# A change to a kernel

A Trainium2 kernel in Tile for eight cores. Each change is traced through the code before it is run; then its result is given, and at the end why.

## The inputs

From the reference program:

~~~python
kernel_name = 'mk_flamingo_gated_d1_seqx_r4_51d8a4'
~~~

The reference program's inputs, by name, type and shape, before any split over the cores:

~~~text
x: bfloat16 [16, 256, 256]
ctx_1024: bfloat16 [16, 256, 256]
g_xattn: bfloat16 [1]
g_ffn: bfloat16 [1]
L0_xattn_Wq: bfloat16 [256, 256]
L0_xattn_bq: bfloat16 [256]
L0_xattn_Wk: bfloat16 [256, 256]
L0_xattn_bk: bfloat16 [256]
L0_xattn_Wv: bfloat16 [256, 256]
L0_xattn_bv: bfloat16 [256]
L0_ffn_router_kernel_DE: bfloat16 [256, 8]
L0_ffn_kernel_gating_EDF: bfloat16 [8, 256, 512]
L0_ffn_kernel_up_EDF: bfloat16 [8, 256, 512]
L0_ffn_kernel_down_EFD: bfloat16 [8, 512, 256]
~~~

## The kernel

This version passes the check below. Lines that stand in the diff are not repeated here, as marked.

~~~python
import concourse.bass as bass
import concourse.tile as tile
from concourse import mybir
F32 = mybir.dt.float32
BF16 = mybir.dt.bfloat16
AF = mybir.ActivationFunctionType
OP = mybir.AluOpType
AX = mybir.AxisListType
PSUM = bass.MemoryType.PSUM
P = 128
D = 256
H = 16
HD = 16
E = 8
F = 512
C = 128
EPS = 1e-5
def input_shard_spec():
    ax = ("core_a", "core_b", "hbm")
    return {"x": (ax, None, None), "ctx_1024": (ax, None, None)}
def kernel(tc, ins, outs):
    nc = tc.nc
    x, ctx = ins["x"], ins["ctx_1024"]
    out = outs[0]
    from contextlib import ExitStack
    I32 = mybir.dt.int32
    U32 = mybir.dt.uint32
    F16 = mybir.dt.float16
    ET = mybir.EngineType
    with ExitStack() as st:
        const = st.enter_context(tc.tile_pool(name="const", bufs=1))
        wpool = st.enter_context(tc.tile_pool(name="wpool", bufs=1))
        act = st.enter_context(tc.tile_pool(name="act", bufs=1))
        work = st.enter_context(tc.tile_pool(name="work", bufs=2))
        ps_s = st.enter_context(tc.tile_pool(name="ps_s", bufs=2, space=PSUM))
        ps_o = st.enter_context(tc.tile_pool(name="ps_o", bufs=1, space=PSUM))
        ps_m = st.enter_context(tc.tile_pool(name="ps_m", bufs=2, space=PSUM))
        def ctile(pool, shape, dt, name):
            return pool.tile(shape, dt, name=name, tag=name)
        def wtile(shape, dt, name, bufs=2):
            return work.tile(shape, dt, name=name, tag=name, bufs=bufs)
        def psum_m(shape, dt):
            return ps_m.tile(shape, dt, name="pm", tag="m")
        def psum_s(shape, dt=F32):
            return ps_s.tile(shape, dt, name="sc", tag="sc")
        def psum_o(shape=(P, 2, 512)):
            return ps_o.tile(list(shape), F32, name="po", tag="po")
        xt = ctile(act, [P, 2, 2, D], BF16, "xt")
        ct = ctile(act, [P, 2, 2, D], BF16, "ct")
        brow = ctile(const, [2, H, 32], BF16, "brow")
        gt = ctile(const, [P, 2], BF16, "gt")
# ... lines 52 to 77 stand in the diff
            u_ = ctile(wpool, [P, 2, F], BF16, f"wu{e}")
            d_ = ctile(wpool, [P, 4, D], BF16, f"wd{e}")
            nc.sync.dma_start(out=g_[:], in_=ins["L0_ffn_kernel_gating_EDF"][e].rearrange("(k p) f -> p k f", p=P))
            nc.sync.dma_start(out=u_[:], in_=ins["L0_ffn_kernel_up_EDF"][e].rearrange("(k p) f -> p k f", p=P))
            nc.sync.dma_start(out=d_[:], in_=ins["L0_ffn_kernel_down_EFD"][e].rearrange("(k p) d -> p k d", p=P))
# ... lines 83 to 128 stand in the diff
                ev(out=dst[:, :, :, 0:HD], in_=pt[:].rearrange("p k (h i) -> p k h i", h=H))
        def xpose(src, b, dst, ev):
# ... lines 131 to 385 stand in the diff
            cc.remote_dma_broadcast_einops(every[:], mine[:].rearrange("p b j d -> p (b j d)"), remote_sem=recv,
                                           repeat="R p f -> S p R f")
            cc.wait_inc(recv, 16, acquire=[every[:]])
        ov = out.rearrange("(r b) (p j) d -> b p r (j d)", b=2, j=2)
        for b in range(2):
            nc.sync.dma_start(out=ov[b], in_=every[:].rearrange("p r (b f) -> b p r f", b=2)[b])
~~~

## The check

Each version is built for the chip and then run in the instruction-level simulator with its race detector on. The run must end, and the outputs must be finite and agree with the reference within bounds. A version can fail by a data race, a semaphore race, a deadlock, NaN or inf, wrong values, a read of memory that it has not written, or a refusal by the build. The simulator fills memory that was never written with NaN and refuses most reads of bytes that still belong to an earlier tile. Tile gives a tile its slot at its first write; tiles of one tag take their slots in the order in which the code first writes them, while other ready work may be reordered; a deadlock over slots is found when the kernel is built.

## Change 1, to the kernel above

~~~diff
--- before.py
+++ after.py
@@ -52,26 +52,64 @@
         bvb = ctile(const, [P, D], BF16, "bvb")
         wr = ctile(const, [P, 2, E], BF16, "wr")
         w_in = {n: ctile(wpool, [P, 2, D], BF16, "raw" + n) for n in ("Wk", "Wq", "Wv")}
-        nc.vector.memset(brow[:], 0.0)
-        def ldw(n):
-            nc.scalar.dma_start(out=w_in[n][:], in_=ins["L0_xattn_" + n].rearrange("(k p) d -> p k d", p=P))
+        wqp = ctile(wpool, [P, 2, H, 32], BF16, "wqp")
+        wkp = ctile(wpool, [P, 2, H, 32], BF16, "wkp")
+        wvT = ctile(wpool, [P, 2, D], BF16, "wvT")
+        ident = ctile(const, [P, P], BF16, "ident")
+        mhalf = ctile(const, [P, 2], F32, "mhalf")
+        va = ctile(act, [P, 2, 2, H, HD + 1], BF16, "va")
+        tg = ctile(const, [P, 2], F32, "tg")
+        dume = ctile(const, [P, 1], F32, "dume")
+        warm = ctile(const, [P, 512], BF16, "warm")
+        bqk = ctile(const, [P, 4, 2], F32, "bqk")
+        cT = ctile(act, [P, 2, 4, P], BF16, "cT")
+        xnT = ctile(act, [P, 2, 4, P], BF16, "xnT")
+        qT = ctile(act, [P, 2, 4, 2 * P], BF16, "qT")
+        kT = ctile(act, [P, 2, 4, 2 * P], BF16, "kT")
+        x1 = ctile(act, [P, 2, 2, D], F32, "x1")
+        mine = ctile(act, [P, 2, 2, D], BF16, "mine")
+        xb = ctile(act, [P, 2, 2, D], F32, "xb")
+        tbv = ctile(const, [P, D], F32, "tbv")
+        identf = ctile(const, [P, P], F32, "identf")
+        onesf = ctile(const, [P, P], F32, "onesf")
+        tri = ctile(const, [P, P], BF16, "tri")
+        ones = ctile(const, [P, P], BF16, "ones")
+        iotac = ctile(const, [P, C], F16, "iotac")
+        iota8 = ctile(const, [P, E], F32, "iota8")
+        wrc = ctile(const, [P, 2, E], F32, "wrc")
+        wrf = ctile(const, [P, 2, E], F32, "wrf")
+        V, A, T, G = nc.vector, nc.scalar, nc.tensor, nc.gpsimd
+        MS = tc.manual_schedule(engines={ET.PE, ET.Activation, ET.DVE, ET.Pool, ET.SP})
+        MS.__enter__()
+        def ldw(eng, n):
+            eng.dma_start(out=w_in[n][:], in_=ins["L0_xattn_" + n].rearrange("(k p) d -> p k d", p=P))
         def ldx(b):
             nc.sync.dma_start(out=xt[:, b], in_=x[b].rearrange("(p j) d -> p j d", j=2))
         def ldc(b):
             nc.sync.dma_start(out=ct[:, b], in_=ctx[b].rearrange("(p j) d -> p j d", j=2))
+        V.memset(warm[:], 1.0)
+        V.memset(brow[:], 0.0)
+        V.memset(wkp[:], 0.0)
+        V.memset(wqp[:], 0.0)
+        V.memset(dume[:], 0.0)
         ldx(0)
-        ldw("Wk")
+        ldw(A, "Wk")
         ldc(0)
-        ldw("Wq")
+        ldw(A, "Wq")
+        G.memset(ident[:], 0.0)
+        G.affine_select(out=ident[:], in_=ident[:], compare_op=OP.not_equal, fill=1.0, base=0,
+                        pattern=[[-1, P]], channel_multiplier=1)
+        G.memset(mhalf[:], -0.5)
         nc.sync.dma_start(out=brow[0:1, :, 0:HD], in_=ins["L0_xattn_bq"].rearrange("(o h i) -> o h i", o=1, h=H))
         nc.sync.dma_start(out=brow[1:2, :, 0:HD], in_=ins["L0_xattn_bk"].rearrange("(o h i) -> o h i", o=1, h=H))
-        ldw("Wv")
+        A.activation(dume[:], dume[:], AF.Exp)
+        ldw(nc.sync, "Wv")
         nc.sync.dma_start(out=gt[:, 0:1], in_=ins["g_xattn"][:].partition_broadcast(P))
         ldx(1)
         ldc(1)
         nc.sync.dma_start(out=bvb[:], in_=ins["L0_xattn_bv"][:].partition_broadcast(P))
+        nc.sync.dma_start(out=wr[:], in_=ins["L0_ffn_router_kernel_DE"].rearrange("(k p) e -> p k e", p=P))
         nc.sync.dma_start(out=gt[:, 1:2], in_=ins["g_ffn"][:].partition_broadcast(P))
-        nc.sync.dma_start(out=wr[:], in_=ins["L0_ffn_router_kernel_DE"].rearrange("(k p) e -> p k e", p=P))
         wg, wu, wd = [], [], []
         for e in range(E):
             g_ = ctile(wpool, [P, 2, F], BF16, f"wg{e}")
@@ -83,46 +121,33 @@
             wg.append(g_)
             wu.append(u_)
             wd.append(d_)
-        wqp = ctile(wpool, [P, 2, H, 32], BF16, "wqp")
-        wkp = ctile(wpool, [P, 2, H, 32], BF16, "wkp")
-        wvT = ctile(wpool, [P, 2, D], BF16, "wvT")
-        nc.vector.memset(wkp[:], 0.0)
-        nc.vector.memset(wqp[:], 0.0)
-        dume = ctile(const, [P, 1], F32, "dume")
-        nc.vector.memset(dume[:], 0.0)
-        nc.scalar.activation(dume[:], dume[:], AF.Exp)
-        ident = ctile(const, [P, P], BF16, "ident")
-        nc.gpsimd.memset(ident[:], 0.0)
-        nc.gpsimd.affine_select(out=ident[:], in_=ident[:], compare_op=OP.not_equal, fill=1.0, base=0,
-                                pattern=[[-1, P]], channel_multiplier=1)
-        mhalf = ctile(const, [P, 2], F32, "mhalf")
-        nc.gpsimd.memset(mhalf[:], -0.5)
-        va = ctile(act, [P, 2, 2, H, HD + 1], BF16, "va")
-        nc.gpsimd.memset(va[:, :, :, :, HD:HD + 1], 1.0)
-        tg = ctile(const, [P, 2], F32, "tg")
-        def layernorm(srcs, tagp):
+        def vcopy(out, in_):
+            V.tensor_copy(out=out, in_=in_)
+        def acopy(out, in_):
+            A.copy(out=out, in_=in_)
+        def ln_stats(srcs, tagp):
             n = len(srcs)
             mv = wtile([P, n, 2], F32, "mv" + tagp)
             bs = wtile([P, n, 6], F32, "bs" + tagp)
             for i, s in enumerate(srcs):
-                nc.vector.bn_stats(out=bs[:, i], in_=s)
-                nc.vector.bn_aggr(out=mv[:, i, :], in_=bs[:, i])
+                V.bn_stats(out=bs[:, i], in_=s)
+            for i, s in enumerate(srcs):
+                V.bn_aggr(out=mv[:, i, :], in_=bs[:, i])
             ve = wtile([P, n], F32, "ve" + tagp)
-            nc.vector.tensor_scalar(out=ve[:], in0=mv[:, :, 1], scalar1=EPS, scalar2=None, op0=OP.add)
+            V.tensor_scalar(out=ve[:], in0=mv[:, :, 1], scalar1=EPS, scalar2=None, op0=OP.add)
             rs = wtile([P, n], F32, "rs" + tagp)
-            nc.gpsimd.tensor_tensor(out=rs[:], in0=ve[:], in1=mhalf[:, 0:n], op=OP.pow)
+            G.tensor_tensor(out=rs[:], in0=ve[:], in1=mhalf[:, 0:n], op=OP.pow)
             return mv, rs
-        bqk = ctile(const, [P, 4, 2], F32, "bqk")
-        cT = ctile(act, [P, 2, 4, P], BF16, "cT")
-        xnT = ctile(act, [P, 2, 4, P], BF16, "xnT")
-        qT = ctile(act, [P, 2, 4, 2 * P], BF16, "qT")
-        kT = ctile(act, [P, 2, 4, 2 * P], BF16, "kT")
+        def ln_apply(dst, srcs, mv, rs):
+            for j, s in enumerate(srcs):
+                V.tensor_scalar(out=dst[:, j], in0=s, scalar1=mv[:, j, 0:1], scalar2=rs[:, j:j + 1],
+                                op0=OP.subtract, op1=OP.mult)
         def w_transposes(n, dst, ev):
             pt = psum_m([P, 2, D], BF16)
             for dk in range(2):
                 for ek in range(2):
-                    nc.tensor.transpose(out=pt[:, dk, ek * P:(ek + 1) * P],
-                                        in_=w_in[n][:, ek, dk * P:(dk + 1) * P], identity=ident[:])
+                    T.transpose(out=pt[:, dk, ek * P:(ek + 1) * P], in_=w_in[n][:, ek, dk * P:(dk + 1) * P],
+                                identity=ident[:])
             if n == "Wv":
                 ev(out=dst[:], in_=pt[:])
             else:
@@ -131,255 +156,314 @@
             pt = psum_m([P, 2, 2, P], BF16)
             for j in range(2):
                 for dk in range(2):
-                    nc.tensor.transpose(out=pt[:, dk, j], in_=src[:, j, dk * P:(dk + 1) * P], identity=ident[:])
+                    T.transpose(out=pt[:, dk, j], in_=src[:, j, dk * P:(dk + 1) * P], identity=ident[:])
             ev(out=dst[:, :, 2 * b:2 * b + 2], in_=pt[:])
-        def proj(b, dst, wp, src, bi, alloc, ng, engs):
-            for g0 in range(0, 4, ng):
-                pp = alloc([P, ng, 2 * P], F32)
-                for gg in range(ng):
-                    g = g0 + gg
-                    for dk in range(2):
-                        nc.tensor.matmul(pp[:, gg], lhsT=wp[:, dk, 4 * g:4 * g + 4].rearrange("p h i -> p (h i)"),
-                                         rhs=src[:, dk, 2 * b:2 * b + 2].rearrange("p j t -> p (j t)"),
-                                         start=(dk == 0), stop=(dk == 1))
-                for gg in range(ng):
-                    g = g0 + gg
-                    if engs[g] == "v":
-                        nc.vector.tensor_scalar(out=dst[:, b, g], in0=pp[:, gg], scalar1=bqk[:, g, bi:bi + 1],
-                                                scalar2=None, op0=OP.add)
-                    else:
-                        nc.scalar.activation(dst[:, b, g], pp[:, gg], AF.Identity, bias=bqk[:, g, bi:bi + 1])
-        def ln1(b):
-            mv, rs = layernorm([xt[:, b, j] for j in range(2)], "1")
-            xn = wtile([P, 2, D], BF16, "xn")
-            for j in range(2):
-                nc.vector.tensor_scalar(out=xn[:, j], in0=xt[:, b, j], scalar1=mv[:, j, 0:1],
-                                        scalar2=rs[:, j:j + 1], op0=OP.subtract, op1=OP.mult)
-            return xn
+        def proj(b, dst, wp, src, bi, alloc, g0, ng, engs):
+            pp = alloc([P, ng, 2 * P], F32)
+            for gg in range(ng):
+                g = g0 + gg
+                for dk in range(2):
+                    T.matmul(pp[:, gg], lhsT=wp[:, dk, 4 * g:4 * g + 4].rearrange("p h i -> p (h i)"),
+                             rhs=src[:, dk, 2 * b:2 * b + 2].rearrange("p j t -> p (j t)"),
+                             start=(dk == 0), stop=(dk == 1))
+            for gg in range(ng):
+                g = g0 + gg
+                if engs[gg] == "v":
+                    V.tensor_scalar(out=dst[:, b, g], in0=pp[:, gg], scalar1=bqk[:, g, bi:bi + 1],
+                                    scalar2=None, op0=OP.add)
+                else:
+                    A.activation(dst[:, b, g], pp[:, gg], AF.Identity, bias=bqk[:, g, bi:bi + 1])
         def vproj(b):
             pv = psum_m([P, 2, D], F32)
             for j in range(2):
                 for dk in range(2):
-                    nc.tensor.matmul(pv[:, j], lhsT=cT[:, dk, 2 * b + j], rhs=wvT[:, dk],
-                                     start=(dk == 0), stop=(dk == 1))
-            nc.vector.tensor_scalar(out=va[:, b, :, :, 0:HD], in0=pv[:].rearrange("p j (h i) -> p j h i", h=H),
-                                    scalar1=tg[:, 0:1], scalar2=None, op0=OP.mult)
-        vcopy = nc.vector.tensor_copy
-        def acopy(out, in_):
-            nc.scalar.copy(out=out, in_=in_)
-        xn0 = ln1(0)
+                    T.matmul(pv[:, j], lhsT=cT[:, dk, 2 * b + j], rhs=wvT[:, dk], start=(dk == 0), stop=(dk == 1))
+            V.tensor_scalar(out=va[:, b, :, :, 0:HD], in0=pv[:].rearrange("p j (h i) -> p j h i", h=H),
+                            scalar1=tg[:, 0:1], scalar2=None, op0=OP.mult)
+        pwm_ = psum_s([P, 512])
+        for i in range(6):
+            T.matmul(pwm_[:], lhsT=warm[:, 0:P], rhs=warm[:], start=True, stop=True)
+        mv0, rs0 = ln_stats([xt[:, 0, j] for j in range(2)], "1")
         w_transposes("Wk", wkp, acopy)
         xpose(ct[:, 0], 0, cT, acopy)
-        w_transposes("Wq", wqp, vcopy)
+        w_transposes("Wq", wqp, acopy)
         pb = psum_m([P, 4, 2], BF16)
         for g in range(4):
-            nc.tensor.transpose(out=pb[:, g, :], in_=brow[:, 4 * g:4 * g + 4, :].rearrange("o h i -> o (h i)"),
-                                identity=ident[0:2, 0:2])
+            T.transpose(out=pb[:, g, :], in_=brow[:, 4 * g:4 * g + 4, :].rearrange("o h i -> o (h i)"),
+                        identity=ident[0:2, 0:2])
+        xn0 = wtile([P, 2, D], BF16, "xn")
+        ln_apply(xn0, [xt[:, 0, j] for j in range(2)], mv0, rs0)
         vcopy(out=bqk[:], in_=pb[:])
+        proj(0, kT, wkp, cT, 1, psum_s, 0, 4, "aaaa")
         xpose(xn0, 0, xnT, vcopy)
-        proj(0, kT, wkp, cT, 1, psum_s, 4, "svvv")
-        proj(0, qT, wqp, xnT, 0, psum_s, 4, "vsss")
+        proj(0, qT, wqp, xnT, 0, psum_s, 0, 4, "vvvv")
         w_transposes("Wv", wvT, vcopy)
-        nc.scalar.activation(tg[:, 0:1], gt[:, 0:1], AF.Tanh)
-        vproj(0)
-        x1 = ctile(act, [P, 2, 2, D], F32, "x1")
-        mine = ctile(act, [P, 2, 2, D], BF16, "mine")
-        xb = ctile(act, [P, 2, 2, D], F32, "xb")
-        def attention(b):
-            po = psum_o()
-            pov = po[:, :, 0:H * (HD + 1)].rearrange("p j (h i) -> p j h i", h=H)
-            for hp in range(8):
-                g, hh = divmod(hp * 2, 4)
-                sc = psum_s([P, 2, 2, 2 * P])
-                for kt in range(2):
-                    for i in range(2):
-                        r = 32 * (hh + i)
-                        nc.tensor.matmul(sc[:, i, kt], lhsT=kT[r:r + 32, b, g, kt * P:(kt + 1) * P],
-                                         rhs=qT[r:r + 32, b, g, :], start=True, stop=True)
-                pr = wtile([P, 2, 2, 2 * P], BF16, "pr", 3)
-                nc.scalar.activation(pr[:], sc[:], AF.Exp, scale=0.25)
+        G.memset(va[:, :, :, :, HD:HD + 1], 1.0)
+        G.tensor_copy(out=identf[:], in_=ident[:])
+        G.memset(onesf[:], 1.0 / D)
+        G.memset(tri[:], 1.0)
+        G.affine_select(out=tri[:], in_=tri[:], compare_op=OP.is_gt, fill=0.0, base=0,
+                        pattern=[[1, P]], channel_multiplier=-1)
+        G.affine_select(out=tri[:], in_=tri[:], compare_op=OP.not_equal, fill=512.0, base=0,
+                        pattern=[[-1, P]], channel_multiplier=1)
+        G.memset(ones[:], 1.0)
+        G.iota(iotac[:], pattern=[[1, C]], base=512, channel_multiplier=0, allow_small_or_imprecise_dtypes=True)
+        G.iota(iota8[:], pattern=[[1, E]], base=0, channel_multiplier=0, allow_small_or_imprecise_dtypes=True)
+        po = {}
+        def scores(b, hp):
+            g, hh = divmod(hp * 2, 4)
+            sc = psum_s([P, 2, 2, 2 * P])
+            for kt in range(2):
                 for i in range(2):
-                    h = hp * 2 + i
-                    for j in range(2):
-                        for kt in range(2):
-                            nc.tensor.matmul(pov[:, j, h], lhsT=pr[:, i, kt, j * P:(j + 1) * P], rhs=va[:, b, kt, h],
-                                             start=(kt == 0), stop=(kt == 1))
+                    r = 32 * (hh + i)
+                    T.matmul(sc[:, i, kt], lhsT=kT[r:r + 32, b, g, kt * P:(kt + 1) * P],
+                             rhs=qT[r:r + 32, b, g, :], start=True, stop=True)
+            pr = wtile([P, 2, 2, 2 * P], BF16, "pr", 3)
+            A.activation(pr[:], sc[:], AF.Exp, scale=0.25)
+            return pr
+        def av(b, hp, pr):
+            if hp == 0:
+                po[b] = psum_o()
+            pov = po[b][:, :, 0:H * (HD + 1)].rearrange("p j (h i) -> p j h i", h=H)
+            for i in range(2):
+                h = hp * 2 + i
+                for j in range(2):
+                    for kt in range(2):
+                        T.matmul(pov[:, j, h], lhsT=pr[:, i, kt, j * P:(j + 1) * P], rhs=va[:, b, kt, h],
+                                 start=(kt == 0), stop=(kt == 1))
+        def attn_out(b):
+            pov = po[b][:, :, 0:H * (HD + 1)].rearrange("p j (h i) -> p j h i", h=H)
             rl = wtile([P, 2, H], F32, "rl")
-            nc.vector.reciprocal(out=rl[:], in_=pov[:, :, :, HD])
+            V.reciprocal(out=rl[:], in_=pov[:, :, :, HD])
             at = wtile([P, 2, H, HD], F32, "at")
-            nc.vector.tensor_tensor(out=at[:], in0=pov[:, :, :, 0:HD],
-                                    in1=rl[:].unsqueeze(3).to_broadcast([P, 2, H, HD]), op=OP.mult)
-            nc.vector.tensor_tensor(out=x1[:, b], in0=at[:].rearrange("p j h i -> p j (h i)"), in1=xb[:, b],
-                                    op=OP.add)
-        tbv = ctile(const, [P, D], F32, "tbv")
-        nc.gpsimd.tensor_scalar(out=tbv[:], in0=bvb[:], scalar1=tg[:, 0:1], scalar2=None, op0=OP.mult)
-        for b in range(2):
-            for j in range(2):
-                nc.gpsimd.tensor_tensor(out=xb[:, b, j], in0=xt[:, b, j], in1=tbv[:], op=OP.add)
-        attention(0)
-        xn1 = ln1(1)
-        xpose(ct[:, 1], 1, cT, vcopy)
-        xpose(xn1, 1, xnT, vcopy)
-        proj(1, kT, wkp, cT, 1, psum_m, 2, "vvvv")
-        proj(1, qT, wqp, xnT, 0, psum_m, 2, "vvvv")
-        vproj(1)
-        identf = ctile(const, [P, P], F32, "identf")
-        nc.gpsimd.tensor_copy(out=identf[:], in_=ident[:])
-        onesf = ctile(const, [P, P], F32, "onesf")
-        nc.gpsimd.memset(onesf[:], 1.0 / D)
-        tri = ctile(const, [P, P], BF16, "tri")
-        nc.gpsimd.memset(tri[:], 1.0)
-        nc.gpsimd.affine_select(out=tri[:], in_=tri[:], compare_op=OP.is_gt, fill=0.0, base=0,
-                                pattern=[[1, P]], channel_multiplier=-1)
-        nc.gpsimd.affine_select(out=tri[:], in_=tri[:], compare_op=OP.not_equal, fill=512.0, base=0,
-                                pattern=[[-1, P]], channel_multiplier=1)
-        ones = ctile(const, [P, P], BF16, "ones")
-        nc.gpsimd.memset(ones[:], 1.0)
-        iotac = ctile(const, [P, C], F16, "iotac")
-        nc.gpsimd.iota(iotac[:], pattern=[[1, C]], base=512, channel_multiplier=0,
-                       allow_small_or_imprecise_dtypes=True)
-        iota8 = ctile(const, [P, E], F32, "iota8")
-        nc.gpsimd.iota(iota8[:], pattern=[[1, E]], base=0, channel_multiplier=0,
-                       allow_small_or_imprecise_dtypes=True)
-        wrc = ctile(const, [P, 2, E], F32, "wrc")
-        wrf = ctile(const, [P, 2, E], F32, "wrf")
-        nc.gpsimd.tensor_copy(out=wrf[:], in_=wr[:])
-        pwm = psum_m([P, E], F32)
-        for dk in range(2):
-            nc.tensor.matmul(pwm[:], lhsT=onesf[:], rhs=wrf[:, dk], start=(dk == 0), stop=(dk == 1))
-        nc.vector.tensor_tensor(out=wrc[:], in0=wrf[:], in1=pwm[:].unsqueeze(1).to_broadcast([P, 2, E]),
-                                op=OP.subtract)
-        attention(1)
-        nc.scalar.activation(tg[:, 1:2], gt[:, 1:2], AF.Tanh)
-        def route(b):
+            V.tensor_tensor(out=at[:], in0=pov[:, :, :, 0:HD],
+                            in1=rl[:].unsqueeze(3).to_broadcast([P, 2, H, HD]), op=OP.mult)
+            V.tensor_tensor(out=x1[:, b], in0=at[:].rearrange("p j h i -> p j (h i)"), in1=xb[:, b], op=OP.add)
+        def route_steps(b, big):
             R = {}
-            ptf = psum_m([P, 2, 2, P], F32)
-            for j in range(2):
-                for dk in range(2):
-                    nc.tensor.transpose(out=ptf[:, dk, j], in_=x1[:, b, j, dk * P:(dk + 1) * P], identity=identf[:])
-            x1T = wtile([P, 2, 2, P], F32, "x1T")
-            vcopy(out=x1T[:], in_=ptf[:])
-            pl = psum_m([P, 2, E], F32)
-            for j in range(2):
-                for dk in range(2):
-                    nc.tensor.matmul(pl[:, j], lhsT=x1T[:, dk, j], rhs=wrc[:, dk], start=(dk == 0), stop=(dk == 1))
-            mv, rs = layernorm([x1[:, b, j] for j in range(2)], "2")
-            lg = wtile([P, 2, E], F32, "lg")
-            vcopy(out=lg[:], in_=pl[:])
-            mx = wtile([P, 2, 8], F32, "mx")
-            ix = wtile([P, 2, 8], U32, "ix")
-            for j in range(2):
-                nc.vector.max(out=mx[:, j], in_=lg[:, j])
-                nc.vector.max_index(out=ix[:, j], in_max=mx[:, j], in_values=lg[:, j])
-            ixf = wtile([P, 2, 2], F32, "ixf")
-            vcopy(out=ixf[:], in_=ix[:, :, 0:2])
-            E12 = wtile([P, 2, 2, E], F32, "E12")
-            nc.vector.tensor_tensor(out=E12[:].rearrange("p j k e -> p (j k) e"),
-                                    in0=iota8[:].unsqueeze(1).to_broadcast([P, 4, E]),
-                                    in1=ixf[:].rearrange("p j k -> p (j k)").unsqueeze(2).to_broadcast([P, 4, E]),
-                                    op=OP.is_equal)
-            m2 = wtile([P, 2, E], BF16, "m2")
-            nc.vector.tensor_tensor(out=m2[:], in0=E12[:, :, 0], in1=E12[:, :, 1], op=OP.add)
-            pp = psum_m([P, 3, E], F32)
-            nc.tensor.matmul(pp[:, 0], lhsT=tri[:], rhs=m2[:, 0], start=True, stop=True)
-            nc.tensor.matmul(pp[:, 1], lhsT=ones[:], rhs=m2[:, 0], start=True, stop=False)
-            nc.tensor.matmul(pp[:, 1], lhsT=tri[:], rhs=m2[:, 1], start=False, stop=True)
-            for j in range(2):
-                nc.tensor.matmul(pp[:, 2], lhsT=ones[:], rhs=m2[:, j], start=(j == 0), stop=(j == 1))
-            pos = wtile([P, 3, E], F32, "pos")
-            vcopy(out=pos[:], in_=pp[:])
-            S = wtile([P, 2, E, C], BF16, "S")
-            for e in range(E):
-                for j in range(2):
-                    nc.vector.tensor_scalar(out=S[:, j, e], in0=iotac[:], scalar1=pos[:, j, e:e + 1], scalar2=None,
-                                            op0=OP.is_equal)
-            hi = wtile([P, 2, D], BF16, "hi")
-            for j in range(2):
-                nc.vector.tensor_scalar(out=hi[:, j], in0=x1[:, b, j], scalar1=mv[:, j, 0:1],
-                                        scalar2=rs[:, j:j + 1], op0=OP.subtract, op1=OP.mult)
-            zz = wtile([P, 2, 8], F32, "zz")
-            nc.gpsimd.tensor_tensor(out=zz[:], in0=mx[:], in1=mx[:, :, 0:1].to_broadcast([P, 2, 8]), op=OP.subtract)
-            nc.gpsimd.tensor_tensor(out=zz[:], in0=zz[:], in1=rs[:].unsqueeze(2).to_broadcast([P, 2, 8]), op=OP.mult)
-            tz = wtile([P, 2, 8], F32, "tz")
-            nc.scalar.activation(tz[:], zz[:], AF.Tanh, scale=0.5)
-            dn = wtile([P, 2, 8], F32, "dn")
-            nc.vector.tensor_scalar(out=dn[:], in0=tz[:], scalar1=-1.0, scalar2=1.0, op0=OP.mult, op1=OP.add)
-            nc.vector.reciprocal(out=dn[:], in_=dn[:])
-            es = wtile([P, 2, 8], F32, "es")
-            nc.vector.scalar_tensor_tensor(out=es[:], in0=tz[:], scalar=1.0, in1=dn[:], op0=OP.add, op1=OP.mult)
-            p1 = wtile([P, 2], F32, "p1")
-            nc.vector.tensor_reduce(out=p1[:], in_=es[:], axis=AX.X, op=OP.add)
-            nc.vector.reciprocal(out=p1[:], in_=p1[:])
-            dd = wtile([P, 2], F32, "dd")
-            nc.vector.scalar_tensor_tensor(out=dd[:], in0=es[:, :, 1], scalar=-1.0, in1=p1[:], op0=OP.add, op1=OP.mult)
-            th = wtile([P, 2], F32, "th")
-            nc.scalar.activation(th[:], dd[:], AF.Tanh, scale=-0.5)
-            w12 = wtile([P, 2, 2], F32, "w12")
-            nc.gpsimd.tensor_scalar(out=w12[:, :, 0], in0=th[:], scalar1=0.5, scalar2=0.5, op0=OP.mult, op1=OP.add)
-            nc.gpsimd.tensor_scalar(out=w12[:, :, 1], in0=th[:], scalar1=-0.5, scalar2=0.5, op0=OP.mult, op1=OP.add)
-            wa = wtile([P, 2, 2, E], F32, "wa")
-            nc.gpsimd.tensor_tensor(out=wa[:].rearrange("p j k e -> p (j k) e"),
-                                    in0=E12[:].rearrange("p j k e -> p (j k) e"),
-                                    in1=w12[:].rearrange("p j k -> p (j k)").unsqueeze(2).to_broadcast([P, 4, E]),
-                                    op=OP.mult)
-            wt = wtile([P, 2, E], BF16, "wt")
-            nc.gpsimd.tensor_tensor(out=wt[:], in0=wa[:, :, 0], in1=wa[:, :, 1], op=OP.add)
-            xg = wtile([P, 2, E, C], BF16, "xg")
-            for eg in range(2):
-                for m in range(2):
-                    pg = psum_m([P, 4, C], F32)
-                    for j in range(2):
-                        nc.tensor.matmul(pg[:].rearrange("p e c -> p (e c)"), lhsT=hi[:, j, m * P:(m + 1) * P],
-                                         rhs=S[:, j, 4 * eg:4 * eg + 4].rearrange("p e c -> p (e c)"),
-                                         start=(j == 0), stop=(j == 1))
-                    (vcopy if m == 0 else acopy)(out=xg[:, m, 4 * eg:4 * eg + 4], in_=pg[:])
+            def s0():
+                ptf = psum_m([P, 2, 2, P], F32)
+                for j in range(2):
+                    for dk in range(2):
+                        T.transpose(out=ptf[:, dk, j], in_=x1[:, b, j, dk * P:(dk + 1) * P], identity=identf[:])
+                x1T = wtile([P, 2, 2, P], F32, "x1T")
+                big(out=x1T[:], in_=ptf[:])
+                R["x1T"] = x1T
+                R["mv"], R["rs"] = ln_stats([x1[:, b, j] for j in range(2)], "2")
+            def s1():
+                pl = psum_m([P, 2, E], F32)
+                for j in range(2):
+                    for dk in range(2):
+                        T.matmul(pl[:, j], lhsT=R["x1T"][:, dk, j], rhs=wrc[:, dk], start=(dk == 0), stop=(dk == 1))
+                lg = wtile([P, 2, E], F32, "lg")
+                vcopy(out=lg[:], in_=pl[:])
+                mx = wtile([P, 2, 8], F32, "mx")
+                ix = wtile([P, 2, 8], U32, "ix")
+                for j in range(2):
+                    V.max(out=mx[:, j], in_=lg[:, j])
+                for j in range(2):
+                    V.max_index(out=ix[:, j], in_max=mx[:, j], in_values=lg[:, j])
+                ixf = wtile([P, 2, 2], F32, "ixf")
+                vcopy(out=ixf[:], in_=ix[:, :, 0:2])
+                E12 = wtile([P, 2, 2, E], F32, "E12")
+                V.tensor_tensor(out=E12[:].rearrange("p j k e -> p (j k) e"),
+                                in0=iota8[:].unsqueeze(1).to_broadcast([P, 4, E]),
+                                in1=ixf[:].rearrange("p j k -> p (j k)").unsqueeze(2).to_broadcast([P, 4, E]),
+                                op=OP.is_equal)
+                m2 = wtile([P, 2, E], BF16, "m2")
+                V.tensor_tensor(out=m2[:], in0=E12[:, :, 0], in1=E12[:, :, 1], op=OP.add)
+                hi = wtile([P, 2, D], BF16, "hi")
+                ln_apply(hi, [x1[:, b, j] for j in range(2)], R["mv"], R["rs"])
+                zz = wtile([P, 2, 8], F32, "zz")
+                G.tensor_tensor(out=zz[:], in0=mx[:], in1=mx[:, :, 0:1].to_broadcast([P, 2, 8]), op=OP.subtract)
+                G.tensor_tensor(out=zz[:], in0=zz[:], in1=R["rs"][:].unsqueeze(2).to_broadcast([P, 2, 8]), op=OP.mult)
+                R.update(m2=m2, E12=E12, hi=hi, zz=zz)
+            def s2():
+                m2 = R["m2"]
+                pp = psum_m([P, 3, E], F32)
+                T.matmul(pp[:, 0], lhsT=tri[:], rhs=m2[:, 0], start=True, stop=True)
+                T.matmul(pp[:, 1], lhsT=ones[:], rhs=m2[:, 0], start=True, stop=False)
+                T.matmul(pp[:, 1], lhsT=tri[:], rhs=m2[:, 1], start=False, stop=True)
+                for j in range(2):
+                    T.matmul(pp[:, 2], lhsT=ones[:], rhs=m2[:, j], start=(j == 0), stop=(j == 1))
+                pos = wtile([P, 3, E], F32, "pos")
+                vcopy(out=pos[:], in_=pp[:])
+                nn = wtile([1, E], I32, "nn")
+                V.tensor_scalar(out=nn[:], in0=pos[0:1, 2], scalar1=1.0, scalar2=float(C), op0=OP.max, op1=OP.min)
+                S = wtile([P, 2, E, C], BF16, "S")
+                for (eng, j, e0, e1) in ((V, 0, 0, 4), (G, 1, 4, 8), (V, 1, 0, 4), (V, 0, 4, 8)):
+                    eng.tensor_tensor(out=S[:, j, e0:e1], in0=iotac[:].unsqueeze(1).to_broadcast([P, e1 - e0, C]),
+                                      in1=pos[:, j, e0:e1].unsqueeze(2).to_broadcast([P, e1 - e0, C]), op=OP.is_equal)
+                R.update(pos=pos, nn=nn, S=S)
+            def s3():
+                tz = wtile([P, 2, 8], F32, "tz")
+                A.activation(tz[:], R["zz"][:], AF.Tanh, scale=0.5)
+                dn = wtile([P, 2, 8], F32, "dn")
+                V.tensor_scalar(out=dn[:], in0=tz[:], scalar1=-1.0, scalar2=1.0, op0=OP.mult, op1=OP.add)
+                V.reciprocal(out=dn[:], in_=dn[:])
+                es = wtile([P, 2, 8], F32, "es")
+                V.scalar_tensor_tensor(out=es[:], in0=tz[:], scalar=1.0, in1=dn[:], op0=OP.add, op1=OP.mult)
+                p1 = wtile([P, 2], F32, "p1")
+                V.tensor_reduce(out=p1[:], in_=es[:], axis=AX.X, op=OP.add)
+                V.reciprocal(out=p1[:], in_=p1[:])
+                dd = wtile([P, 2], F32, "dd")
+                V.scalar_tensor_tensor(out=dd[:], in0=es[:, :, 1], scalar=-1.0, in1=p1[:], op0=OP.add, op1=OP.mult)
+                R["dd"] = dd
+            def s4():
+                th = wtile([P, 2], F32, "th")
+                A.activation(th[:], R["dd"][:], AF.Tanh, scale=-0.5)
+                w12 = wtile([P, 2, 2], F32, "w12")
+                G.tensor_scalar(out=w12[:, :, 0], in0=th[:], scalar1=0.5, scalar2=0.5, op0=OP.mult, op1=OP.add)
+                G.tensor_scalar(out=w12[:, :, 1], in0=th[:], scalar1=-0.5, scalar2=0.5, op0=OP.mult, op1=OP.add)
+                wa = wtile([P, 2, 2, E], F32, "wa")
+                G.tensor_tensor(out=wa[:].rearrange("p j k e -> p (j k) e"),
+                                in0=R["E12"][:].rearrange("p j k e -> p (j k) e"),
+                                in1=w12[:].rearrange("p j k -> p (j k)").unsqueeze(2).to_broadcast([P, 4, E]),
+                                op=OP.mult)
+                wt = wtile([P, 2, E], BF16, "wt")
+                G.tensor_tensor(out=wt[:], in0=wa[:, :, 0], in1=wa[:, :, 1], op=OP.add)
+                R["wt"] = wt
+            return R, [s0, s1, s2, s3, s4]
+        def gather(R, eg, evs):
+            if eg == 0:
+                R["xg"] = wtile([P, 2, E, C], BF16, "xg")
+            for m in range(2):
+                pg = psum_m([P, 4, C], F32)
+                for j in range(2):
+                    T.matmul(pg[:].rearrange("p e c -> p (e c)"), lhsT=R["hi"][:, j, m * P:(m + 1) * P],
+                             rhs=R["S"][:, j, 4 * eg:4 * eg + 4].rearrange("p e c -> p (e c)"),
+                             start=(j == 0), stop=(j == 1))
+                evs[m](out=R["xg"][:, m, 4 * eg:4 * eg + 4], in_=pg[:])
+        def slot_weights(R):
             pw = psum_m([P, E], F32)
             for e in range(E):
                 for j in range(2):
-                    nc.tensor.matmul(pw[:, e:e + 1], lhsT=S[:, j, e], rhs=wt[:, j, e:e + 1], start=(j == 0), stop=(j == 1))
-            wsl = wtile([P, E], F32, "wsl")
-            vcopy(out=wsl[:], in_=pw[:])
-            R.update(xg=xg, S=S, wsl=wsl, pos=pos)
-            return R
-        def scat_t(R):
-            ST = wtile([P, E, 2, P], BF16, "ST")
-            for eg in range(2):
-                pt = psum_m([P, 4, 2, P], BF16)
-                for ei in range(4):
-                    for j in range(2):
-                        nc.tensor.transpose(out=pt[:, ei, j], in_=R["S"][:, j, 4 * eg + ei], identity=ident[:])
-                (vcopy if eg else acopy)(out=ST[:, 4 * eg:4 * eg + 4], in_=pt[:])
-            R["ST"] = ST
-        def experts(b, R):
-            xg, wsl = R["xg"], R["wsl"]
-            ys = wtile([P, E, D], BF16, "ys")
-            for e in range(E):
-                pgu = psum_s([P, 2, 4, C])
-                for gu, w in ((0, wg), (1, wu)):
-                    for f in range(4):
-                        for dk in range(2):
-                            nc.tensor.matmul(pgu[:, gu, f], lhsT=w[e][:, dk, f * P:(f + 1) * P], rhs=xg[:, dk, e],
-                                             start=(dk == 0), stop=(dk == 1))
-                sg = wtile([P, 4, C], BF16, "sg", 3)
-                nc.scalar.activation(sg[:], pgu[:, 0], AF.Silu)
-                hT = wtile([P, 4, C], BF16, "hT", 3)
-                nc.vector.tensor_tensor(out=hT[:], in0=pgu[:, 1], in1=sg[:], op=OP.mult)
-                py = psum_m([P, D], F32)
+                    T.matmul(pw[:, e:e + 1], lhsT=R["S"][:, j, e], rhs=R["wt"][:, j, e:e + 1],
+                             start=(j == 0), stop=(j == 1))
+            R["wsl"] = wtile([P, E], F32, "wsl")
+            vcopy(out=R["wsl"][:], in_=pw[:])
+        def scat_t(R, eg, ev):
+            if eg == 0:
+                R["ST"] = wtile([P, E, 2, P], BF16, "ST")
+            pt = psum_m([P, 4, 2, P], BF16)
+            for ei in range(4):
+                for j in range(2):
+                    T.transpose(out=pt[:, ei, j], in_=R["S"][:, j, 4 * eg + ei], identity=ident[:])
+            ev(out=R["ST"][:, 4 * eg:4 * eg + 4], in_=pt[:])
+        def ffn_in(R, e):
+            pgu = psum_s([P, 2, 4, C])
+            for gu, w in ((0, wg), (1, wu)):
                 for f in range(4):
-                    nc.tensor.matmul(py[:], lhsT=hT[:, f], rhs=wd[e][:, f], start=(f == 0), stop=(f == 3))
-                nc.scalar.activation(ys[:, e], py[:], AF.Copy, scale=wsl[:, e:e + 1])
-            pf = psum_o()
+                    for dk in range(2):
+                        T.matmul(pgu[:, gu, f], lhsT=w[e][:, dk, f * P:(f + 1) * P], rhs=R["xg"][:, dk, e],
+                                 start=(dk == 0), stop=(dk == 1))
+            sg = wtile([P, 4, C], BF16, "sg", 3)
+            A.activation(sg[:], pgu[:, 0], AF.Silu)
+            hT = wtile([P, 4, C], BF16, "hT", 3)
+            V.tensor_tensor(out=hT[:], in0=pgu[:, 1], in1=sg[:], op=OP.mult)
+            return hT
+        def ffn_out(R, e, hT):
+            if e == 0:
+                R["ys"] = wtile([P, E, D], BF16, "ys")
+            py = psum_m([P, D], F32)
+            for f in range(4):
+                T.matmul(py[:], lhsT=hT[:, f], rhs=wd[e][:, f], start=(f == 0), stop=(f == 3))
+            A.activation(R["ys"][:, e], py[:], AF.Copy, scale=R["wsl"][:, e:e + 1])
+        def scatter(R, e):
+            if e == 0:
+                R["pf"] = psum_o()
             for j in range(2):
-                for e in range(E):
-                    nc.tensor.matmul(pf[:, j, 0:D], lhsT=R["ST"][:, e, j], rhs=ys[:, e], start=(e == 0), stop=(e == E - 1))
-                nc.vector.scalar_tensor_tensor(out=mine[:, b, j], in0=pf[:, j, 0:D], scalar=tg[:, 1:2], in1=x1[:, b, j],
-                                               op0=OP.mult, op1=OP.add)
-        R0 = route(0)
-        scat_t(R0)
-        R1 = route(1)
-        experts(0, R0)
-        scat_t(R1)
-        experts(1, R1)
+                T.matmul(R["pf"][:, j, 0:D], lhsT=R["ST"][:, e, j], rhs=R["ys"][:, e], start=(e == 0), stop=(e == E - 1))
+        def finish(b, R):
+            for j in range(2):
+                V.scalar_tensor_tensor(out=mine[:, b, j], in0=R["pf"][:, j, 0:D], scalar=tg[:, 1:2], in1=x1[:, b, j],
+                                       op0=OP.mult, op1=OP.add)
+        mv1 = {}
+        def b1_ln():
+            mv1["s"] = ln_stats([xt[:, 1, j] for j in range(2)], "1")
+        def b1_xn():
+            mv1["xn"] = wtile([P, 2, D], BF16, "xn")
+            ln_apply(mv1["xn"], [xt[:, 1, j] for j in range(2)], *mv1["s"])
+        def xb_prep():
+            G.tensor_scalar(out=tbv[:], in0=bvb[:], scalar1=tg[:, 0:1], scalar2=None, op0=OP.mult)
+            for b in range(2):
+                for j in range(2):
+                    G.tensor_tensor(out=xb[:, b, j], in0=xt[:, b, j], in1=tbv[:], op=OP.add)
+            G.tensor_copy(out=wrf[:], in_=wr[:])
+        def router_centre():
+            pwm = psum_m([P, E], F32)
+            for dk in range(2):
+                T.matmul(pwm[:], lhsT=onesf[:], rhs=wrf[:, dk], start=(dk == 0), stop=(dk == 1))
+            V.tensor_tensor(out=wrc[:], in0=wrf[:], in1=pwm[:].unsqueeze(1).to_broadcast([P, 2, E]), op=OP.subtract)
+        R0, r0 = route_steps(0, vcopy)
+        R1, r1 = route_steps(1, acopy)
+        def tanh0():
+            A.activation(tg[:, 0:1], gt[:, 0:1], AF.Tanh)
+        fill = {
+            0: [tanh0, lambda: vproj(0), b1_ln],
+            1: [xb_prep, lambda: xpose(ct[:, 1], 1, cT, vcopy)],
+            2: [b1_xn, lambda: proj(1, kT, wkp, cT, 1, psum_m, 0, 2, "vv")],
+            3: [lambda: xpose(mv1["xn"], 1, xnT, vcopy)],
+            4: [lambda: proj(1, kT, wkp, cT, 1, psum_m, 2, 2, "vv")],
+            5: [lambda: proj(1, qT, wqp, xnT, 0, psum_m, 0, 2, "vv")],
+            6: [lambda: proj(1, qT, wqp, xnT, 0, psum_m, 2, 2, "vv")],
+            7: [lambda: vproj(1)],
+            8: [router_centre],
+            9: [lambda: attn_out(0)],
+            10: [r0[0]],
+            11: [],
+            12: [r0[1]],
+            13: [],
+            14: [r0[2]],
+            15: [r0[3]],
+        }
+        prs = {}
+        N = 16
+        prs[0] = scores(0, 0)
+        for p in range(N):
+            if p + 1 < N:
+                prs[p + 1] = scores((p + 1) // 8, (p + 1) % 8)
+            if p == 0:
+                for f in fill[0]:
+                    f()
+            av(p // 8, p % 8, prs.pop(p))
+            if p > 0:
+                for f in fill[p]:
+                    f()
+        r0[4]()
+        A.activation(tg[:, 1:2], gt[:, 1:2], AF.Tanh)
+        gather(R0, 0, (vcopy, acopy))
+        attn_out(1)
+        gather(R0, 1, (vcopy, acopy))
+        r1[0]()
+        slot_weights(R0)
+        def moe(b, R, fill):
+            hs = {}
+            for s in range(E + 2):
+                if s < E:
+                    hs[s] = ffn_in(R, s)
+                for f in fill.get(s, ()):
+                    f()
+                if 0 <= s - 1 < E:
+                    ffn_out(R, s - 1, hs.pop(s - 1))
+                if 0 <= s - 2 < E:
+                    scatter(R, s - 2)
+            finish(b, R)
+        moe(0, R0, {
+            0: [lambda: scat_t(R0, 0, vcopy)],
+            1: [r1[1], lambda: scat_t(R0, 1, acopy)],
+            2: [],
+            3: [r1[2]],
+            4: [r1[3]],
+            5: [r1[4]],
+            6: [lambda: gather(R1, 0, (vcopy, acopy))],
+            7: [lambda: gather(R1, 1, (vcopy, acopy)), lambda: slot_weights(R1)],
+        })
+        moe(1, R1, {
+            0: [lambda: scat_t(R1, 0, vcopy)],
+            1: [lambda: scat_t(R1, 1, acopy)],
+        })
+        MS.__exit__(None, None, None)
         every = ctile(act, [P, 8, 1024], BF16, "every")
         with tc.collective(replica_groups=[list(range(8))], shared_outs=[every[:]], sems=1) as cc:
             (recv,) = cc.sems
~~~

### Trace

1. The diff, hunk by hunk.
 - Hunk 1 (allocations and loads): tiles move to the top; `warm` [P,512] BF16 is new; `tc.manual_schedule(engines={PE, Activation, DVE, Pool, SP})` is entered; memsets and Pool constants move; `ldw` takes an engine; `wr` loads before `gt[:, 1:2]`.
 - Hunk 2 (layernorm): `layernorm` becomes `ln_stats` and `ln_apply`; same work tags.
 - Hunk 3 (body): `proj` takes `g0`; warm-up matmuls go into tag `sc`; attention becomes `scores`, `av`, `attn_out`; routing becomes `s0` to `s4`; the experts become `ffn_in`, `ffn_out`, `scatter`; three `fill` tables interleave them. Tags touched: `sc` (2 slots), `m` (2 slots), `po` (1 slot).
 - End: `MS.__exit__` before `every` and the collective.

2. PSUM space. Tag `sc` at its largest is [P,2,2,256] or [P,2,4,128] F32, 4 KiB, 2 banks, times 2 = 4 banks. Tag `po` is [P,2,512] F32, 4 KiB, 2 banks, one slot. Tag `m` is at most 2 KiB, one bank, times 2. The sum is 8 banks, all that the Trainium skill's PSUM page gives per partition. There is no spare slot anywhere. `warm` adds 1 KiB of SBUF, which is small.

3. Early loads and memsets. `V.memset(wkp[:], 0.0)` stands before `w_transposes("Wk", wkp, acopy)`, and `V.memset(brow[:], 0.0)` before the two bias DMAs into `brow`. `V.memset(warm[:], 1.0)` stands before the six matmuls that read it. `ident` is filled by `G.affine_select` before the first transpose. The bytes of `dume` are zeroed before `A.activation(dume[:], dume[:], AF.Exp)`. No read of unwritten bytes arises here.

4. `ln_stats` and `ln_apply`. `mhalf[:, 0:n]` has n = 2 and is set on Pool early. `ve`, `rs`, `mv` carry tags with bufs=2, and at most two generations per suffix exist. In `mv1["s"]`, `b1_ln` is in fill 0 and `b1_xn` in fill 2, so the name exists when it is read. This closes.

5. `proj`. With `g0=0, ng=4` and "aaaa", `engs[gg]` runs over 0..3; with `g0=2, ng=2` and "vv", `g` is 2 and 3 and `gg` 0 and 1. All four groups are written for each batch. For batch 1 the last q groups come in fill 6, and `scores(1, 0)` is issued at p = 7, after fill 6. Batch 1's `vproj(1)` is in fill 7, before `av(1, 0)` at p = 8. The data order is right.

6. `S` in `s2`. The four pieces are (j0, 0–4), (j1, 4–8), (j1, 0–4), (j0, 4–8): all of j × e. Pool reads `iotac` and `pos`, both SBUF, which is legal since only PSUM is closed to Pool. `nn` is written and not read in the printed code; harmless.

7. The attention loop by hand. First trip p = 0: `scores(0,0)` came before the loop, `scores(0,1)` is issued, then fill 0 (`tanh0`, `vproj(0)`, `b1_ln`), then `av(0,0)`, which makes `po[0]`. Tag `sc` holds two tiles, each released by its own Exp, issued at once after its matmuls. `pr` has three slots and at most two are live. Middle trip p = 7: `scores(1,0)`, `av(0,7)` as the last write of `po[0]`, then `vproj(1)`.

8. Trip p = 8: `scores(1,1)` is issued, then `av(1,0)`. Since `hp == 0`, `po[b] = psum_o()` runs for b = 1, and the matmul into `pov[:, 0, 0]` is the first write of the second `po` tile. Question: is the single slot free at that point? The pool is `tc.tile_pool(name="ps_o", bufs=1, space=PSUM)`. The slot belongs to `po[0]` until all its accessors are done. Its readers are in `attn_out(0)`: `V.reciprocal(out=rl[:], in_=pov[:, :, :, HD])` and the `at` product. The table has `9: [lambda: attn_out(0)]`, so these are issued one trip later, after `av(1,0)` and `av(1,1)`. PE therefore waits at `av(1,0)` for two Vector instructions written later.

9. Question: can Vector reach those two instructions while PE is stopped? Under `manual_schedule` for PE and DVE, by its name, each engine keeps the written order. What Vector has between `vproj(1)` and `attn_out(0)` is fill 8, `router_centre`. It does `T.matmul(pwm[:], lhsT=onesf[:], rhs=wrf[:, dk], ...)` on PE and then `V.tensor_tensor(out=wrc[:], in0=wrf[:], in1=pwm[:]..., op=OP.subtract)`. The order on PE is: `av(1,0)`, then the `pwm` matmuls. The order on Vector is: `wrc`, then the `rl` reciprocal and the `at` product.

10. The edges:
 - `av(1,0)` on PE waits for `at` on Vector (release of the only `po` slot).
 - `at` on Vector is behind `wrc` on Vector.
 - `wrc` waits for the `pwm` matmuls (read after write).
 - the `pwm` matmuls on PE are behind `av(1,0)`.
 This is a closed cycle. Nothing timing-dependent is in it. The Trainium skill's PSUM page calls the ScalarE and VectorE queues strict FIFO and says matmuls start and complete in program order, so the hardware cannot step round either queue.

11. Could a reordering open it? If a scheduler were free to lift `attn_out(0)` above `wrc` on Vector, the slot would become free, since `rl` and `at` need only `po[0]`, complete at p = 7, and `xb` from fill 1. The former kernel wrote `attention(0)` entire, with its readers, before `attention(1)`, so it met no such need. Here the manual region names both engines, and the use of interleaved fills only makes sense if the order is kept. How `manual_schedule` treats a blocked slot is not printed; that is the remaining doubt.

12. The other `po` uses. `pf` of moe 0 is first written in `scatter(R0, 0)` at s = 2, after `attn_out(1)`. `pf` of moe 1 is first written after `finish(0, R0)`. Both readers come before the next first write. Only the `po[0]` to `po[1]` passage is inverted.

13. Accumulation in `scatter`. For each e the two j groups alternate with `start=(e == 0)`. Two open groups in one bank would lose sums, by the PSUM page. `pf[:, j, 0:D]` has a stride of 512 F32 = 2 KiB per j, so j = 0 and j = 1 lie in different banks. The suspicion closes.

14. Tag `m` elsewhere. Each `psum_m` tile is evacuated before the next `psum_m` tile is written, in the written order: in `ffn_out` by `A.activation(R["ys"][:, e], ...)`, in `gather` by `evs[m]`, in `scat_t` by `ev`. `slot_weights(R0)` stands before moe 0, whose first `ffn_out` reads `R["wsl"]`; for R1 it is in fill 7 of moe 0. `wt` for R0 comes from `r0[4]()` before it, and for R1 from fill 5. `ST` is complete at s = 1, before `scatter` at s = 2. These close.

15. Weighing. Values, initialisation and bank use hold on every traced place. The `po` slot inversion at p = 8 with `router_centre` in front of `attn_out(0)` is a cycle on every schedule that keeps written order on PE and DVE, and it is met while slots are given, when the kernel is built. The forecast is a deadlock, with doubt only about how strictly the manual region holds the order.

Verdict before the run: it deadlocks (chance of passing: 10 in 100).

### Result

The version was refused by the build.

~~~text
AssertionError: tensor_tensor on nc.gpsimd: is_equal with in0 dt.float16, in1 dt.float32 and out dt.bfloat16 has no Pool-engine datapath: with a floating-point out the Pool engine runs only pow, or add, subtract and mult on floating-point inputs (neuron-cc: NCC_IBIR766 "the Pool engine only supports pow/add/subtract/mult for float TensorTensor", or NCC_IXCG966 / NCC_IXCG083 when in0 is a 32- or 64-bit integer); use nc.vector.tensor_tensor
~~~

## Trying a fix

The message refuses a Pool `is_equal` with in0 float16, in1 float32 and out bfloat16. In `s2` these are `iotac` (F16), `pos` (F32) and `S` (BF16), in the piece `(G, 1, 4, 8)`, which step 6 cleared on memory space alone. The former kernel built all of `S` on Vector; the new engine table set the fault off. A repair can compare that piece on an engine that has the operation; Vector already runs the other three, and `E12` too. The build stopped before slots were given, so the cycle of steps 8 to 10 stands untested but follows from the code: `av(1, 0)` needs the slot that `attn_out(0)` frees. Putting `attn_out(0)` behind `vproj(1)` in fill 7 writes both readers of `po[0]` before that first write.

~~~diff
--- before.py
+++ after.py
@@ -292,5 +292,5 @@
                 V.tensor_scalar(out=nn[:], in0=pos[0:1, 2], scalar1=1.0, scalar2=float(C), op0=OP.max, op1=OP.min)
                 S = wtile([P, 2, E, C], BF16, "S")
-                for (eng, j, e0, e1) in ((V, 0, 0, 4), (G, 1, 4, 8), (V, 1, 0, 4), (V, 0, 4, 8)):
+                for (eng, j, e0, e1) in ((V, 0, 0, 4), (V, 1, 4, 8), (V, 1, 0, 4), (V, 0, 4, 8)):
                     eng.tensor_tensor(out=S[:, j, e0:e1], in0=iotac[:].unsqueeze(1).to_broadcast([P, e1 - e0, C]),
                                       in1=pos[:, j, e0:e1].unsqueeze(2).to_broadcast([P, e1 - e0, C]), op=OP.is_equal)
@@ -408,7 +408,7 @@
             5: [lambda: proj(1, qT, wqp, xnT, 0, psum_m, 0, 2, "vv")],
             6: [lambda: proj(1, qT, wqp, xnT, 0, psum_m, 2, 2, "vv")],
-            7: [lambda: vproj(1)],
+            7: [lambda: vproj(1), lambda: attn_out(0)],
             8: [router_centre],
-            9: [lambda: attn_out(0)],
+            9: [],
             10: [r0[0]],
             11: [],
~~~

All four pieces of `S` now run on Vector, and the remaining Pool `tensor_tensor` calls use only pow, add, subtract and mult. After `av(0, 7)`, `attn_out(0)` needs only complete `po[0]` and `xb` from fill 1, so the slot is free without `router_centre`. No tile or bank is added, and `x1` is ready earlier than `r0[0]` needs it. The remaining risk is a build rule or a manual-order fault hidden behind the first refusal. Chance of passing: 82 in 100.

The patched version passed the check.

The run confirms the patched version as a whole, though not on a chip. The Vector piece cures the refusal and gives up the Pool share of `S`. No run tested the move of `attn_out(0)` alone. The try says the cycle "follows from the code", but it rests on strict written order in `manual_schedule`, whose handling of a blocked slot is not printed. No other printed Pool call needs mending.

## Why change 1 failed

The rule that decides the case is the message's own: with a floating-point output, the Pool engine runs a `tensor_tensor` only as pow, or as add, subtract or mult on floating-point inputs. It is a rule on the operation and its dtypes, apart from the rule that closes PSUM to Pool. Before the change, `nc.vector.tensor_scalar` made every piece of `S`, which kept the comparison off Pool.

On a chip. The build refuses this version, so no program exists and nothing reaches a chip.

The trace in hindsight. Step 6 went wrong. It gave the coverage of the four pieces and went on with "Pool reads `iotac` and `pos`, both SBUF, which is legal since only PSUM is closed to Pool". It checked memory and not the operation. The diff itself showed the move, as the removed lines had `nc.vector.tensor_scalar`.

The forecast rested on steps 8 to 11, a cycle through the single `po` slot. No run shows whether that order deadlocks: the build refused the first version for another fault, and the patched version changed the order together with the engine. The suspicion therefore stays open, with the doubt that step 11 named. Step 11 also erred in a detail that decides nothing: `rl` and `at` do not need `xb`, which only the later add into `x1` reads. Step 15 weighed values, initialisation and bank use and left out whether each engine has its operation, and the verdict named a deadlock where the build refused an instruction.

To carry over. When a change moves an elementwise instruction to the Pool engine, check the operation together with its input and output dtypes, not only the operands' memory; by the message, a `tensor_tensor` comparison with a floating-point output is refused there.
